# A change to a kernel

A Trainium2 kernel in raw Bass. Each change is traced through the code before it is run; then its result is given, and at the end why.

## The inputs

From the reference program:

~~~python
kernel_name = 'mk_rec_standalone_d1_rec_r8_0d486d'
~~~

The reference program's inputs, by name, type and shape:

~~~text
r_cont_features: float32 [1024, 20]
r_item_id: int32 [1024]
r_past_interactions: int32 [1024, 10]
r_price_rank: int32 [1024]
r_city: int32 [1024]
r_last_item: int32 [1024]
r_impression_index: int32 [1024]
r_past_interactions_sess: int32 [1024, 30]
r_past_actions_sess: int32 [1024, 30]
r_last_click_item: int32 [1024]
r_last_click_impression: int32 [1024]
r_last_interact_index: int32 [1024]
r_neighbor_prices: float32 [1024, 25]
r_city_platform: int32 [1024]
L0_rec_mask: bool [1024, 10]
L0_rec_emb_item: float32 [62500, 128]
L0_rec_emb_price: float32 [30, 128]
L0_rec_emb_city: float32 [6250, 128]
L0_rec_emb_imp: float32 [30, 128]
L0_rec_emb_act: float32 [10, 128]
L0_rec_emb_cp: float32 [7500, 128]
L0_rec_gru_wih0: float32 [2, 192, 256]
L0_rec_gru_whh0: float32 [2, 192, 64]
L0_rec_gru_bih0: float32 [2, 192]
L0_rec_gru_bhh0: float32 [2, 192]
L0_rec_gru_wih1: float32 [2, 192, 128]
L0_rec_gru_whh1: float32 [2, 192, 64]
L0_rec_gru_bih1: float32 [2, 192]
L0_rec_gru_bhh1: float32 [2, 192]
L0_rec_bn_g: float32 [1920]
L0_rec_bn_b: float32 [1920]
L0_rec_w1: float32 [1852, 1920]
L0_rec_b1: float32 [1852]
L0_rec_w2: float32 [256, 1920]
L0_rec_b2: float32 [256]
L0_rec_wout: float32 [256]
L0_rec_bout: float32 []
~~~

## The kernel

This version passes the check below. Parts that the changes do not touch are left out, as marked.

~~~python
from contextlib import ExitStack
import concourse.bass as bass
from concourse import mybir
ALU = mybir.AluOpType
ACT = mybir.ActivationFunctionType
F32 = mybir.dt.float32
F32R = mybir.dt.float32r
BF16 = mybir.dt.bfloat16
I32 = mybir.dt.int32
U32 = mybir.dt.uint32
P = 128
H = 64
T = 30
B = 1024
BT = B // P
C = 2
CW = B // C
PAIRS = T // 2
PEEL = 3
OWN = PAIRS - PEEL
NPAST = 10
STATS_END = T // 2 + 7
FT = 15
MT = 15
H1 = 1852
N2 = 256
EPS = 1e-5
V_ITEM, V_CITY, V_CP, V_PRICE, V_IMP, V_ACT = 62500, 6250, 7500, 30, 30, 10
SMALL = T + 4
G_ITEM, G_LAST, G_LCI, G_CITY, G_CP, G_POOL = range(6)
(X_PRICE, X_IMP, X_LCIMP, X_LII, X_ITEM, X_POOL, X_CITY, X_LAST, X_LCI, X_CP, X_INTER, X_ILAST, X_ILC, X_IMPL,
 X_SESS) = range(FT)
REFERENCE_TILES = (X_ITEM, X_POOL, X_PRICE, X_CITY, X_LAST, X_IMP, X_INTER, X_ILAST, X_SESS, X_LCI, X_LCIMP,
                   X_LII, X_ILC, X_IMPL, X_CP)
NS = 4
FD = FT - NS
NG = FT - 1
EARLY = 8
ROWS = 96
V_SMALL = 30
R_SECOND, R_CONT, R_CONT2, R_SUM2, R_NEIGH, R_SQ = 0, 1, 32, 64, 65, 96
N_CONT, N_NEIGH = 20, 25
def rec_kernel(nc, d, out):
    xT_dram = nc.dram_tensor("session_x_T", (T, P, B), F32, kind="Internal").ap()
    h0_dram = nc.dram_tensor("layer0_h_T", (T, P, B), F32, kind="Internal").ap()
    small_dram = nc.dram_tensor("small_ids", (SMALL, B), BF16, kind="Internal").ap()
    ctx = ExitStack()
    with ctx:
        def sb(name, shape, dt=F32):
            return ctx.enter_context(nc.sbuf_tensor(name, shape, dt))
        def sem(name):
            return ctx.enter_context(nc.semaphore(name))
        ident = sb("ident", [P, P])
        ones = sb("ones", [P, 1])
# ... lines 55 to 69 left out
        emb_n = sb("emb_n", [P, NS, V_SMALL])
# ... lines 71 to 76 left out
        prime = sb("prime", [1, 16])
        NCOL = T + NPAST + 5
# ... lines 79 to 81 left out
        other = sb("other", [P, B])
# ... lines 83 to 86 left out
        tmp = sb("tmp", [P, FT])
# ... lines 88 to 92 left out
        with nc.sbuf_tensor("XH", [P, FT, B], F32) as XH:
# ... lines 94 to 96 left out
        with ExitStack() as gru:
            def gb(name, shape, dt=F32):
                return gru.enter_context(nc.sbuf_tensor(name, shape, dt))
# ... lines 100 to 106 left out
            E = gb("E", [P, 6, BT, P])
# ... lines 108 to 110 left out
        y_lo = sb("y_lo", [P, B], F32R)
        w2_hi = sb("w2_hi", [P, N2], F32R)
        w2_lo = sb("w2_lo", [P, N2], F32R)
        x_hi = sb("x_hi", [P, FD, B], F32R)
        w_hi = sb("w_hi", [P, 2, FD, P], F32R)
        w_lo = sb("w_lo", [P, 2, FD, P], F32R)
        tab = sb("tab", [ROWS, 2, NS * P], BF16)
        tab_mid = sb("tab_mid", [V_SMALL, NS * P], BF16)
        sb("space", [P, 3 * P * 2])
        feat_oh = sb("feat_oh", [ROWS, NS, B], BF16)
        tab_rest = sb("tab_rest", [V_SMALL, 2, NS * P])
        xs = work[:, 0:4 * B].rearrange("p (par f b) -> p par f b", par=2, f=2)
        xe = work[:, 4 * B:8 * B].rearrange("p (par f b) -> p par f b", par=2, f=2)
        ring = work[:, 8 * B:12 * B].rearrange("p (par f t e) -> p par f t e", par=2, f=2, t=BT)
        gate_tiles = ([XH[:, k, :] for k in (9, 10, 11, 12)], [xe[:, k // 2, k % 2, :] for k in range(4)])
        r, z, n, zc = ([tiles[k].rearrange("p (c b) -> p c b", c=C) for tiles in gate_tiles] for k in range(4))
# ... lines 127 to 136 left out
        part = XH[0:V_ACT, 5, 0:3 * 6 * H // 2].bitcast(BF16).rearrange("p (k n) -> p k n", k=3)
        emb_rest = XH[0:30, 9, 0:2 * 2 * P].rearrange("p (k e n) -> p k e n", k=2, e=2)
        emb_part = XH[0:30, 10, 0:3 * P].bitcast(BF16).rearrange("p (k e n) -> p k e n", k=3, e=2)
        feat_rows = XH[0:ROWS, 4:6, :].rearrange("p a b -> p (a b)").bitcast(BF16).rearrange("p (k b) -> p k b", k=4)
        sum2 = h1[0:1, 0, :]
        h2 = h1
        y = other[0:1, :]
        ps = ctx.enter_context(nc.psum_tensor("ps", [P, 8, CW], F32))
        ps_r, ps_z, ps_xn = ps[:, 0:2, :], ps[:, 2:4, :], ps[:, 4:6, :]
        ps_t = ps[:, 7, :]
        def ps_hn(c, own):
            return ps[:, 6 + c * own, :]
        s_pre_w = sem("weights_loaded")
# ... lines 150 to 159 left out
        s_fpool = sem("past_column_pooled")
# ... lines 161 to 173 left out
        s_hhi, s_hlo, s_wsp = sem("h_high_part"), sem("h_low_part"), sem("recurrent_weights_split")
        s_max = sem("session_max")
        s_ft, s_fe = sem("feature_product"), [sem("feature_evacuated_by_act"), sem("feature_evacuated_by_dve")]
        s_frow = sem("feature_rows_loaded")
        s_foh = sem("feature_onehots")
        s_fx = sem("feature_norm_steps")
        s_stat = sem("feature_statistics")
        s_feat = sem("all_features_but_session")
        s_pw = sem("pool_feature_step")
        s_acc = sem("row_sums_accumulated")
        s_rows = sem("row_sums")
        s_sum = sem("sum_rows_placed")
        s_plo = sem("early_features_split")
        s_oth = sem("other_rows")
        s_c2 = sem("cont_squared")
        s_sqrt = sem("deviation")
# ... lines 190 to 196 left out
        s_embn = sem("small_tables_normalised")
        s_tp = sem("table_product")
        s_tab = sem("table_parts")
# ... lines 200 to 212 left out
        N_W = 20
        L1N = 2 * T
        def col(j):
            return ids_ok[:, j * BT:(j + 1) * BT]
        block = ctx.enter_context(nc.Block())
        @block.sync
        def _(sp):
# ... lines 220 to 222 left out
            for dst, src in ((ident[:], d["ident"]), (cmp_act[:], d["cmp_act"]), (cmp_emb[:], d["cmp_emb"]),
# ... lines 224 to 227 left out
                             (bn1[:], d["bn1"]), (bn2[:], d["bn2"]), (b1[:], d["b1"]), (b2[:], d["b2"])):
                sp.dma_start(dst, src).then_inc(s_pre_w, 16)
            sp.wait_ge(s_dve, 1)
            for l in range(2):
# ... lines 232 to 241 left out
            def load_x(S, par):
                sp.dma_start(xs[:, par, 0, :], xT_dram[S]).then_inc(s_xs[par], 16)
                sp.dma_start(xs[:, par, 1, :], xT_dram[T - 1 - S]).then_inc(s_xs[par], 16)
            def load_actions(S, par):
                sp.dma_start(act_rows[0:32, par, :], small_dram[S].partition_broadcast(32)).then_inc(s_ar[par], 16)
                sp.dma_start(act_rows[32:64, par, :], small_dram[T - 1 - S].partition_broadcast(32)).then_inc(s_ar[par], 16)
            def load1(S, par):
                sp.dma_start(xs[:, par, 0, :], h0_dram[S]).then_inc(s_xs[par], 16)
                sp.dma_start(xs[:, par, 1, :], h0_dram[T - 1 - S]).then_inc(s_xs[par], 16)
            def store_h(S):
                for c in range(C):
                    sp.wait_ge(s_h, 2 * S + c + 3)
                    sp.dma_start(h0_dram[S, 0:H, c * CW:(c + 1) * CW], h[0:H, c, :]).then_inc(s_hs[c], 16)
                    sp.dma_start(h0_dram[T - 1 - S, H:P, c * CW:(c + 1) * CW], h[H:P, c, :]).then_inc(s_hs[c], 16)
# ... lines 256 to 259 left out
            with sp.Fori(0, (T // 2 - PEEL) // 2) as i:
                for u in range(2):
                    S = i * 2 + u
# ... lines 263 to 283 left out
            with sp.Fori((T // 2 - PEEL) // 2, T // 2 - 1) as i:
                for u in range(2):
                    S = i * 2 + u
# ... lines 287 to 302 left out
            with sp.Fori(0, T // 2 - 1) as i:
                for u in range(2):
                    S = i * 2 + u
# ... lines 306 to 325 left out
        def _(pool):
            pool.wait_ge(s_idok, 3)
            def gather(dst, idx, table, done):
                pool.indirect_dma_start(dst, None, table,
                                        bass.IndirectOffsetOnAxis(ap=idx.bitcast(U32), axis=0)).then_inc(done, 16)
            def gather_pair(j, par, first=False):
                nc.gpsimd.tensor_copy(ids_now[:, par, :], ids_ok[:, bass.ds(j * (2 * BT), 2 * BT)]).then_inc(s_now, 1)
                pool.wait_ge(s_now, j + 1)
                pool.sem_inc(s_tick_pool, 1)
                for f in range(2):
                    for b in range(BT):
                        gather(ring[:, par, f, b, :], ids_now[:, par, f * BT + b:f * BT + b + 1], d["emb_item"],
                               s_gath[par])
# ... lines 339 to 350 left out
            def past_column(k):
                pool.wait_ge(s_fpool, k)
                nc.gpsimd.tensor_copy(ids_now[:, 1, 0:BT], ids_ok[:, bass.ds((k + T) * BT, BT)]).then_inc(s_fnow, 1)
                pool.wait_ge(s_fnow, k)
                pool.sem_inc(s_tick_pool, 1)
                for b in range(BT):
                    gather(ring[:, 0, 0, b, :], ids_now[:, 1, b:b + 1], d["emb_item"], s_fring)
# ... lines 358 to 365 left out
            G = nc.gpsimd
            steps = [0]
            def link(ins):
                ins.then_inc(s_pw, 1)
                steps[0] += 1
                pool.wait_ge(s_pw, steps[0])
# ... lines 372 to 399 left out
        def _(pe):
# ... lines 401 to 404 left out
            def transpose_quarter(q, par, w_gath, w_ev):
                if q == 0:
                    pe.wait_ge(s_gath[par], w_gath)
                pe.wait_ge(s_ev, w_ev)
                f, half = q // 2, q % 2
                for k in range(4):
                    last = nc.tensor.transpose(ps_t[:, k * P:(k + 1) * P], ring[:, par, f, 4 * half + k, :], ident[:])
                last.then_inc(s_t, 1)
            def x_product(l, c, par, N):
                pe.wait_ge(s_zc, N + 1)
                pe.wait_ge(s_t2, N + 1)
                for g, bank in enumerate((ps_r, ps_z, ps_xn)):
                    for f in range(2):
                        last = nc.tensor.matmul(bank[f * H:(f + 1) * H, c, :], wx[l][:, f, g, :],
                                                xs[:, par, f, c * CW:(c + 1) * CW], start=True,
                                                stop=(l == 1 and g == 2), skip_group_check=True)
                if l == 0:
                    for g, bank in enumerate((ps_r, ps_z, ps_xn)):
                        last = nc.tensor.matmul(bank[:, c, :], act_tab[:, g, :],
                                                onehot[:, par, c * CW:(c + 1) * CW], start=False, stop=(g == 2),
                                                skip_group_check=True)
                last.then_inc(s_px, 1)
            def h_product(l, c, N, own):
                def part(w, rhs, g, bank, start=False, stop=False):
                    return nc.tensor.matmul(bank, w[:, l, g, :], rhs[:, c, :], start=start, stop=stop,
                                            skip_group_check=True)
                pe.wait_ge(s_hhi, N + 1 + 2 * l)
                for w in (wh_lo, wh_hi):
                    part(w, h_hi, 0, ps_r[:, c, :])
                if not own:
                    pe.wait_ge(s_t1, N + 1)
                part(wh_lo, h_hi, 2, ps_hn(c, own), start=True)
                part(wh_hi, h_hi, 2, ps_hn(c, own))
                pe.wait_ge(s_hlo, N + 1 + 2 * l)
                part(wh_hi, h_lo, 0, ps_r[:, c, :], stop=True).then_inc(s_pr, 1)
                part(wh_hi, h_lo, 2, ps_hn(c, own), stop=True).then_inc(s_phn, 1)
                for w in (wh_lo, wh_hi):
                    part(w, h_hi, 1, ps_z[:, c, :])
                part(wh_hi, h_lo, 1, ps_z[:, c, :], stop=True).then_inc(s_pz, 1)
            for j in range(PEEL):
                for q in range(4):
# ... lines 446 to 448 left out
            with pe.Fori(0, (T // 2 - PEEL) // 2) as i:
                for u in range(2):
                    S = i * 2 + u
# ... lines 452 to 463 left out
            pe.wait_ge(s_ev, 4 * PAIRS + 1)
            pe.wait_ge(s_t1, 2 * OWN + 1)
            with pe.Fori((T // 2 - PEEL) // 2, T // 2) as i:
                for u in range(2):
                    S = i * 2 + u
                    pe.wait_ge(s_xs[u], (i + 1) * 32)
                    pe.wait_ge(s_oh, S + 1)
                    for c in range(C):
                        x_product(0, c, u, S * 2 + c)
                        h_product(0, c, S * 2 + c, 1)
            pe.wait_ge(s_fgath, 16 * BT * 5)
            pe.wait_ge(s_fpool, NPAST)
            pe.wait_ge(s_foh, 1)
            pe.wait_ge(s_h, 2 * T + 2)
            for k, (slot, x) in enumerate(FEATURES):
                if k >= 4:
                    pe.wait_ge(s_fe[k % 2], (k - 4) // 2 + 1)
                for half in range(2):
                    bank = ps[:, 2 * (k % 4) + half, :]
                    if k < 6:
                        for q in range(4):
                            last = nc.tensor.transpose(bank[:, q * P:(q + 1) * P], E[:, slot, 4 * half + q, :], ident[:])
                    else:
                        last = nc.tensor.matmul(bank, emb_tab[:, slot, :], feat_oh[:, k - 6, half * CW:(half + 1) * CW],
# ... lines 488 to 491 left out
            with pe.Fori(T // 2, T) as i:
                for u in range(2):
                    S = i * 2 + u
                    pe.wait_ge(s_xs[u], (i + 1) * 32)
                    for c in range(C):
                        x_product(1, c, u, S * 2 + c)
                        h_product(1, c, S * 2 + c, 1)
            def table_product(par, w_w1, w_m1e):
                pe.wait_ge(s_w1[par], w_w1)
                pe.wait_ge(s_m1e, w_m1e)
                for t in range(NS):
                    last = nc.tensor.matmul(ps[0:V_SMALL, 4 + 2 * par, t * P:(t + 1) * P], emb_n[:, t, :],
                                            w1r[:, par, t, :], start=True, stop=True)
                last.then_inc(s_tp, 1)
            def feature_products(par, half, k):
                bank, cols = ps[:, 4 + 2 * par + half, :], slice(half * CW, (half + 1) * CW)
                for w, x in ((w_lo, x_hi), (w_hi, x_lo), (w_hi, x_hi)):
                    nc.tensor.matmul(bank, w[:, par, k, :], x[:, k, cols], start=(k == 0 and w is w_lo), stop=False,
                                     skip_group_check=True)
            def onehot_products(par, half):
                for t in range(NS):
                    last = nc.tensor.matmul(ps[:, 4 + 2 * par + half, :], tab[:, par, t * P:(t + 1) * P],
                                            feat_oh[:, t, half * CW:(half + 1) * CW], start=False, stop=(t == NS - 1),
                                            skip_group_check=True)
                last.then_inc(s_m1, 1)
            def dense1(m, par, w_w1, w_m1e):
                pe.wait_ge(s_lo, m + 1)
                pe.wait_ge(s_tab, 6 * m + 6)
                for half in range(2):
                    for k in range(FD):
                        feature_products(par, half, k)
                    onehot_products(par, half)
                    if half == 0:
                        table_product(1 - par, w_w1, w_m1e)
            def dense2(n, start=False, stop=False):
                pe.wait_ge(s_ylo, n + 1)
                for w, x in ((w2_lo, y_hi), (w2_hi, y_lo), (w2_hi, y_hi)):
                    for m2 in range(2):
                        for half in range(2):
                            last = nc.tensor.matmul(ps[:, 2 * m2 + half, :], w[:, m2 * P:(m2 + 1) * P],
                                                    x[:, half * CW:(half + 1) * CW], start=(start and w is w2_lo),
                                                    stop=(stop and w is w2_hi and x is y_hi), skip_group_check=True)
                last.then_inc(s_m2, 1)
            pe.wait_ge(s_embn, 1)
            pe.wait_ge(s_max, 2 * T + 2)
            table_product(0, 16, 2)
            table_product(1, 16, 2)
            pe.wait_ge(s_acc, 1)
            for k in range(2):
                for half in range(2):
                    last = nc.tensor.matmul(ps[0:1, 2 * k + half, :], ones[:], acc[:, k, half * CW:(half + 1) * CW],
                                            start=True, stop=True)
            last.then_inc(s_rows, 1)
            pe.wait_ge(s_lo, 1)
            for k in range(FD):
                if k < EARLY:
                    pe.wait_ge(s_plo, k + 1)
                else:
                    pe.wait_ge(s_app, k - EARLY + 1)
                for half in range(2):
                    if k == 0 and half == 0:
                        pe.wait_ge(s_tab, 6)
                    feature_products(0, half, k)
            for half in range(2):
                onehot_products(0, half)
            dense2(1, start=True)
            with pe.Fori(0, MT // 2) as i:
                for u in range(2):
                    m = i * 2 + u
                    dense1(m + 1, 1 - u, i * 16 + 32, m * 2 + 4)
# ... lines 562 to 570 left out
        def _(act):
            act.wait_ge(s_pre_w, 16 * N_W)
            act.wait_ge(s_dve, 5)
            def evacuate(j, q, par):
                act.wait_ge(s_t, j * 4 + q + 1)
                nc.scalar.activation(xe[:, par, q // 2, (q % 2) * CW:(q % 2 + 1) * CW], ps_t, ACT.Copy).then_inc(s_ev, 1)
            def store_pair(j, par):
                act.wait_ge(s_ev, j * 4 + 5)
                act.dma_start(xT_dram[j], xe[:, par, 0, :]).then_inc(s_xd[par], 16)
                act.dma_start(xT_dram[T - 1 - j], xe[:, par, 1, :]).then_inc(s_xd[par], 16)
            def gates(l, c, N):
                act.wait_ge(s_pr, N + 1)
                nc.scalar.activation(r[l][:, c, :], ps_r[:, c, :], ACT.Sigmoid, bias=brz[:, l, 0:1]).then_inc(s_r, 1)
                act.wait_ge(s_pz, N + 1)
                nc.scalar.activation(z[l][:, c, :], ps_z[:, c, :], ACT.Sigmoid, bias=brz[:, l, 1:2]).then_inc(s_z, 1)
                nc.scalar.activation(zc[l][:, c, :], ps_z[:, c, :], ACT.Sigmoid, bias=brz_neg[:, l, 1:2], scale=-1.0)\
                    .then_inc(s_zc, 1)
            def new(l, c, N):
                act.wait_ge(s_t2, N + 3)
                nc.scalar.activation(n[l][:, c, :], t_buf[:, c, :], ACT.Tanh, bias=bih[:, l, 2:3]).then_inc(s_n, 1)
            def high(l, c, N):
                act.wait_ge(s_h, N + 3 + 2 * l)
                nc.scalar.activation(h_hi[:, c, :], h[:, c, :], ACT.Copy).then_inc(s_hhi, 1)
            nc.scalar.activation(y[:, 0:1], ones[0:1, :], ACT.Sigmoid)
            for j in range(PEEL):
                if j >= 2:
                    act.wait_ge(s_xd[j % 2], 32 * (j // 2) + 1)
                for q in range(4):
                    evacuate(j, q, j % 2)
                store_pair(j, j % 2)
            with act.Fori(0, (T // 2 - PEEL) // 2) as i:
                for u in range(2):
                    S = i * 2 + u
# ... lines 604 to 615 left out
                    high(0, 1, S * 2 + 1)
            def chain_steps(l, first, end):
                with act.Fori(first, end) as i:
                    for u in range(2):
                        for c in range(C):
                            gates(l, c, i * 4 + 2 * u + c)
                            new(l, c, i * 4 + 2 * u + c)
                            high(l, c, i * 4 + 2 * u + c)
# ... lines 624 to 626 left out
                bk = 2 * (k % 4)
                nc.scalar.activation(XH[:, FEATURES[k][1], :], ps[:, bk:bk + 2, :].rearrange("p a b -> p (a b)"),
                                     ACT.Copy).then_inc(s_fe[0], 1)
            act.wait_ge(s_xd[0], 32 * 8 + 1)
            act.wait_ge(s_xd[1], 32 * 7 + 1)
            chain_steps(1, T // 2, STATS_END)
            act.wait_ge(s_oth, 80)
            nc.scalar.activation(other[R_CONT2:R_CONT2 + N_CONT, :], other[R_CONT2:R_CONT2 + N_CONT, :], ACT.Square)\
                .then_inc(s_c2, 1)
            act.wait_ge(s_fx, 2)
            nc.scalar.activation(tmp[:, 0:NG], tmp[:, 0:NG], ACT.Sqrt).then_inc(s_sqrt, 1)
            chain_steps(1, STATS_END, T)
            act.wait_ge(s_max, 2 * T + 2)
            def split_hi(m, par, w_w1, w_m1):
                act.wait_ge(s_w1[par], w_w1)
                if w_m1 is not None:
                    act.wait_ge(s_m1, w_m1)
                nc.scalar.activation(w_hi[:, par], w1r[:, par, NS:FT], ACT.Copy).then_inc(s_hi, 1)
            split_hi(0, 0, 16, None)
            act.wait_ge(s_plo, EARLY + 1)
            for k in range(EARLY, FD):
                if k == FD - 1:
                    act.wait_ge(s_fx, 9)
                    nc.scalar.activation(tmp[:, NG:FT], tmp[:, NG:FT], ACT.Sqrt).then_inc(s_sqrt, 1)
                    act.wait_ge(s_fx, 13)
                    nc.scalar.activation(XH[:, X_SESS, :], XH[:, X_SESS, :], ACT.Identity, bias=std[:, NG:FT],
                                         scale=ac[:, 0, NG:FT]).then_inc(s_nact, 1)
                    act.wait_ge(s_nact, 1)
                nc.scalar.activation(x_hi[:, k, :], XH[:, NS + k, :], ACT.Copy).then_inc(s_xhi, 1)
            act.wait_ge(s_rows, 1)
            nc.scalar.activation(sum2, ps[0:1, 0:2, :].rearrange("p a b -> p (a b)"), ACT.Square).then_inc(s_sum, 1)
            nc.scalar.activation(other[R_SQ:R_SQ + 1, :], ps[0:1, 2:4, :].rearrange("p a b -> p (a b)"), ACT.Copy)\
                .then_inc(s_sum, 1)
            split_hi(1, 1, 16, None)
            def deviation(par, w_bn):
                act.wait_ge(s_bn, w_bn)
                nc.scalar.activation(fold2[:, par, 0:1], fold2[:, par, 0:1], ACT.Sqrt).then_inc(s_dev, 1)
            def second_high(n, src):
                act.wait_ge(s_norm, n)
                act.sem_inc(s_tick_act, 1)
                if not isinstance(n, int) or n > 1:
                    act.wait_ge(s_m2, n - 1)
                nc.scalar.activation(y_hi[:], src, ACT.Copy).then_inc(s_yhi, 1)
            def relu1(m, par):
                act.wait_ge(s_ylo, m + 1)
                for half in range(2):
                    act.wait_ge(s_m1, m * 2 + half + 1)
                    act.sem_inc(s_tick_act, 1)
                    nc.scalar.activation(h1[:, par, half * CW:(half + 1) * CW], ps[:, 4 + 2 * par + half, :], ACT.Relu,
                                         bias=b1[:, bass.ds(m, 1)]).then_inc(s_m1e, 1)
                deviation(par, m * 7 + 10)
# ... lines 678 to 696 left out
        def _(dve):
            V = nc.vector
# ... lines 699 to 710 left out
            V.memset(prime[:, 1:2], 0.0).then_inc(s_t1, 1)
            V.memset(prime[:, 2:3], 0.0).then_inc(s_ev, 1)
            for c in range(C):
                V.memset(prime[:, 6 + c:7 + c], 0.0).then_inc(s_hs[c], 1)
                V.memset(prime[:, 10 + c:11 + c], 0.0).then_inc(s_m1e, 1)
                V.memset(prime[:, 8 + c:9 + c], 0.0).then_inc(s_xd[c], 1)
            V.memset(prime[:, 5:6], 0.0).then_inc(s_fpool, 1)
            V.memset(prime[:, 3:4], 0.0).then_inc(s_px, 2)
            V.memset(prime[:, 13:14], 0.0).then_inc(s_ylo, 1)
            V.memset(XH[:, X_SESS, :], -3.0e38).then_inc(s_max, 2)
            dve.wait_ge(s_ids, 48)
# ... lines 722 to 743 left out
            dve.wait_ge(s_dve, 3)
            V.tensor_scalar(brz_neg[:], brz[:], -1.0, None, ALU.mult).then_inc(s_dve, 2)
            dve.wait_ge(s_tabps, 1)
            count = [5]
            def link(ins):
                ins.then_inc(s_dve, 1)
                count[0] += 1
                dve.wait_ge(s_dve, count[0])
            for parts, rest, src in ((part, part_rest, ps_hn(0, 0)[0:V_ACT, 0:384]), (emb_part, emb_rest, emb_s[:])):
# ... lines 753 to 756 left out
                link(V.tensor_copy(parts[:, 2], rest[:, 1]))
            V.memset(prime[:, 4:5], 0.0).then_inc(s_tabps, 1)
            def build_onehot(S, par, w_rows):
                dve.wait_ge(s_ar[par], w_rows)
                dve.wait_ge(s_px, S * 2)
                V.tensor_scalar(onehot[:, par, :], act_rows[:, par, :], cmp_act[:], None, ALU.is_equal).then_inc(s_oh, 1)
            def cell(l, c, N, w_store, own=1):
                dve.wait_ge(s_r, N + 1)
                dve.wait_ge(s_phn, N + 1)
                V.scalar_tensor_tensor(t_buf[:, c, :], ps_hn(c, own), bhh[:, l, 2:3], r[l][:, c, :], ALU.add, ALU.mult)\
                    .then_inc(s_t1, 1)
                dve.wait_ge(s_t1, N + 2)
                V.tensor_tensor(t_buf[:, c, :], t_buf[:, c, :], ps_xn[:, c, :], ALU.add).then_inc(s_t2, 1)
                dve.wait_ge(s_z, N + 1)
                V.tensor_tensor(zh[:, c, :], z[l][:, c, :], h[:, c, :], ALU.mult).then_inc(s_zh, 1)
                dve.wait_ge(s_zh, N + 1)
                dve.wait_ge(s_zc, N + 3)
                dve.wait_ge(s_n, N + 1)
                V.tensor_tensor(n[l][:, c, :], n[l][:, c, :], zc[l][:, c, :], ALU.mult).then_inc(s_m, 1)
                dve.wait_ge(s_m, N + 1)
                if w_store is not None:
                    dve.wait_ge(s_hs[c], w_store)
                V.tensor_tensor(h[:, c, :], n[l][:, c, :], zh[:, c, :], ALU.add).then_inc(s_h, 1)
            def low(l, c, N):
                dve.wait_ge(s_hhi, N + 3 + 2 * l)
                V.tensor_tensor(h_lo[:, c, :], h[:, c, :], h_hi[:, c, :], ALU.subtract).then_inc(s_hlo, 1)
            build_onehot(0, 0, 32)
            def past_max(k):
                dve.wait_ge(s_fring, (k + 1) * (16 * BT))
                dve.wait_ge(s_fpool, k)
                V.tensor_tensor(E[:, G_POOL], E[:, G_POOL], ring[:, 0, 0], ALU.max).then_inc(s_fpool, 1)
            with dve.Fori(0, OWN // 2) as i:
                for u in range(2):
                    S = i * 2 + u
                    cell(0, 0, S * 2, S * 32 + 1, 0)
                    build_onehot(S + 1, (u + 1) % 2, (i + (u + 1) // 2 + 1) * 32)
                    low(0, 0, S * 2)
                    cell(0, 1, S * 2 + 1, S * 32 + 1, 0)
                    low(0, 1, S * 2 + 1)
            with dve.Fori(OWN // 2, T // 2 - 1) as i:
                for u in range(2):
                    S = i * 2 + u
                    cell(0, 0, S * 2, S * 32 + 1)
                    build_onehot(S + 1, (u + 1) % 2, (i + (u + 1) // 2 + 1) * 32)
                    low(0, 0, S * 2)
                    cell(0, 1, S * 2 + 1, S * 32 + 1)
                    low(0, 1, S * 2 + 1)
                past_max(i - (T // 2 - NPAST))
            dve.wait_ge(s_frow, 64)
            dve.wait_ge(s_t, 4 * PAIRS)
            V.tensor_scalar(feat_oh[:, :, :], feat_rows[:, :, :], cmp_emb[:], None, ALU.is_equal).then_inc(s_foh, 1)
            cell(0, 0, 2 * (T - 2), 32 * (T - 2) + 1)
            build_onehot(T - 1, 1, 32 * (T // 2))
            low(0, 0, 2 * (T - 2))
            cell(0, 1, 2 * (T - 2) + 1, 32 * (T - 2) + 1)
            low(0, 1, 2 * (T - 2) + 1)
            for c in range(C):
                cell(0, c, 2 * (T - 1) + c, 32 * (T - 1) + 1)
                low(0, c, 2 * (T - 1) + c)
            past_max(NPAST - 1)
            for k in range(1, 10, 2):
                dve.wait_ge(s_ft, k + 1)
                bk = 2 * (k % 4)
                V.tensor_copy(XH[:, FEATURES[k][1], :], ps[:, bk:bk + 2, :].rearrange("p a b -> p (a b)"))\
                    .then_inc(s_fe[1], 1)
            for c in range(C):
                dve.wait_ge(s_hs[c], 32 * T + 1)
            dve.wait_ge(s_hlo, 2 * T + 2)
            V.memset(h[:], 0.0).then_inc(s_h, 2)
            V.memset(h_hi[:].bitcast(F32), 0.0).then_inc(s_hhi, 2)
            V.memset(h_lo[:].bitcast(F32), 0.0).then_inc(s_hlo, 2)
            def cell_max(c, N):
                cell(1, c, N, None)
                dve.wait_ge(s_h, N + 5)
                dve.wait_ge(s_max, N - (2 * T - 2))
                V.tensor_tensor(XH[:, X_SESS, c * CW:(c + 1) * CW], XH[:, X_SESS, c * CW:(c + 1) * CW],
                                h[:, c, :], ALU.max).then_inc(s_max, 1)
                low(1, c, N)
            def chain_steps(first, end, with_stats):
                with dve.Fori(first, end) as i:
                    for u in range(2):
                        for c in range(C):
                            cell_max(c, i * 4 + 2 * u + c)
                            if with_stats:
                                k = i * 2 + (u - T)
                                V.bn_stats(st[:, bass.ds(k, 1), c, :], XH[:, bass.ds(k, 1), c * CW:(c + 1) * CW])
            dve.wait_ge(s_fe[0], 5)
            chain_steps(T // 2, T // 2 + 3, True)
            dve.wait_ge(s_feat, 1)
            chain_steps(T // 2 + 3, STATS_END, True)
            def fold(a, b, at, w_sqrt):
                dve.wait_ge(s_fx, at)
                V.tensor_scalar(tmp[:, a:b], mv1[:, a:b, 1], EPS, None, ALU.add).then_inc(s_fx, 1)
                dve.wait_ge(s_sqrt, w_sqrt)
                V.reciprocal(std[:, a:b], tmp[:, a:b]).then_inc(s_fx, 1)
                dve.wait_ge(s_fx, at + 2)
                V.tensor_tensor(ac[:, 0, a:b], std[:, a:b], bn1[:, 0, a:b], ALU.mult).then_inc(s_fx, 1)
                dve.wait_ge(s_fx, at + 3)
                V.tensor_tensor(ac[:, 1, a:b], ac[:, 0, a:b], mv1[:, a:b, 0], ALU.mult).then_inc(s_fx, 1)
                dve.wait_ge(s_fx, at + 4)
                V.tensor_tensor(std[:, a:b], bn1[:, 1, a:b], ac[:, 1, a:b], ALU.subtract).then_inc(s_fx, 1)
            V.memset(prime[:, 14:15], 0.0).then_inc(s_stat, 1)
            dve.wait_ge(s_stat, 1)
            for k in range(NG):
                last = V.bn_aggr(mv1[:, k, :], st[:, k, :, :].rearrange("p a b -> p (a b)"))
            last.then_inc(s_fx, 1)
            fold(0, NG, 1, 1)
            chain_steps(STATS_END, T, False)
            def split_lo(m, par, w_m1):
                if w_m1 is not None:
                    dve.wait_ge(s_m1, w_m1)
                dve.wait_ge(s_hi, m + 1)
                V.tensor_tensor(w_lo[:, par], w1r[:, par, NS:FT], w_hi[:, par], ALU.subtract).then_inc(s_lo, 1)
            def normalise(par, m, src, col, at):
                for half in range(2):
                    if m is not None:
                        dve.wait_ge(s_m1e, m * 2 + half + 3)
                    last = V.bn_stats(st2[:, par, half, :], src[:, half * CW:(half + 1) * CW])
                last.then_inc(s_bn, 1)
                dve.wait_ge(s_bn, at + 1)
                dve.sem_inc(s_tick_dve, 1)
                V.bn_aggr(mv2[:, par, :], st2[:, par].rearrange("p a b -> p (a b)")).then_inc(s_bn, 1)
                dve.wait_ge(s_bn, at + 2)
                V.tensor_scalar(fold2[:, par, 0:1], mv2[:, par, 1:2], EPS, None, ALU.add).then_inc(s_bn, 1)
                dve.wait_ge(s_dev, 1 if m is None else m + 2)
                V.reciprocal(fold2[:, par, 1:2], fold2[:, par, 0:1]).then_inc(s_bn, 1)
                dve.wait_ge(s_bn, at + 4)
                V.tensor_tensor(fold2[:, par, 2:3], fold2[:, par, 1:2], bn2[:, 0, col], ALU.mult).then_inc(s_bn, 1)
                dve.wait_ge(s_bn, at + 5)
                V.tensor_tensor(fold2[:, par, 3:4], fold2[:, par, 2:3], mv2[:, par, 0:1], ALU.mult).then_inc(s_bn, 1)
                dve.wait_ge(s_bn, at + 6)
                V.tensor_tensor(fold2[:, par, 4:5], bn2[:, 1, col], fold2[:, par, 3:4], ALU.subtract).then_inc(s_bn, 1)
                dve.wait_ge(s_bn, at + 7)
                V.tensor_scalar(src, src, fold2[:, par, 2:3], fold2[:, par, 4:5], ALU.mult, ALU.add).then_inc(s_norm, 1)
            def tables(m, par, w_m1):
                def step(k, ins):
                    ins.then_inc(s_tab, 1)
                    dve.wait_ge(s_tab, m * 6 + k)
                    dve.sem_inc(s_tick_dve, 1)
                dve.wait_ge(s_tp, m + 1)
                dve.sem_inc(s_tick_dve, 1)
                if w_m1 is not None:
                    dve.wait_ge(s_m1, w_m1)
                src = ps[0:V_SMALL, 4 + 2 * par, :]
                step(1, V.tensor_copy(tab[0:V_SMALL, par, :], src))
                step(2, V.tensor_tensor(tab_rest[:, 0, :], src, tab[0:V_SMALL, par, :], ALU.subtract))
                step(3, V.tensor_copy(tab_mid[:], tab_rest[:, 0, :]))
                V.tensor_copy(tab[32:32 + V_SMALL, par, :], tab_mid[:]).then_inc(s_tab, 1)
                step(5, V.tensor_tensor(tab_rest[:, 1, :], tab_rest[:, 0, :], tab_mid[:], ALU.subtract))
                V.tensor_copy(tab[64:64 + V_SMALL, par, :], tab_rest[:, 1, :]).then_inc(s_tab, 1)
            def second_low(n, slot, w_w2, src):
                dve.wait_ge(s_w2[slot], w_w2)
                dve.sem_inc(s_tick_dve, 1)
                if not isinstance(n, int) or n > 1:
                    dve.wait_ge(s_m2, n - 1)
                V.tensor_copy(w2_hi[:], w2r[:, slot, :]).then_inc(s_w2hi, 1)
                dve.wait_ge(s_yhi, n)
                V.tensor_tensor(y_lo[:], src, y_hi[:], ALU.subtract)
                dve.wait_ge(s_w2hi, n)
                V.tensor_tensor(w2_lo[:], w2r[:, slot, :], w2_hi[:], ALU.subtract).then_inc(s_ylo, 1)
            dve.wait_ge(s_max, 2 * T + 2)
            split_lo(0, 0, None)
            for half in range(2):
                last = V.bn_stats(st[:, X_SESS, half, :], XH[:, X_SESS, half * CW:(half + 1) * CW])
            last.then_inc(s_fx, 1)
            dve.wait_ge(s_fx, 7)
            V.bn_aggr(mv1[:, X_SESS, :], st[:, X_SESS].rearrange("p a b -> p (a b)")).then_inc(s_fx, 1)
            fold(NG, FT, 8, 2)
            dve.wait_ge(s_rows, 1)
            V.memset(tab[:], 0.0).then_inc(s_embn, 1)
            dve.wait_ge(s_embn, 2)
            tables(0, 0, None)
            for k in range(EARLY, FD):
                dve.wait_ge(s_xhi, k - EARLY + 1)
                V.tensor_tensor(x_lo[:, k, :], XH[:, NS + k, :], x_hi[:, k, :], ALU.subtract).then_inc(s_app, 1)
            dve.wait_ge(s_sum, 2)
            V.tensor_copy(other[R_SUM2:R_SUM2 + 1, :], sum2).then_inc(s_sum, 1)
            V.tensor_tensor(other[R_SECOND:R_SECOND + 1, :], sum2, ps[0:1, 2:4, :].rearrange("p a b -> p (a b)"),
                            ALU.subtract).then_inc(s_sum, 1)
# ... lines 936 to 940 left out
            tables(1, 1, None)
            dve.wait_ge(s_c2, 2)
            normalise(0, None, other[:], slice(MT, MT + 1), 0)
            second_low(1, 2, 16, other[:])
# ... lines 945 to 947 left out
                    normalise(u, m, h1[:, u, :], bass.ds(m, 1), m * 7 + 7)
                    second_low(m + 2, u, (i + 1) * 16, h1[:, u, :])
                    split_lo(m + 2, u, m * 2 + 2)
                    tables(m + 2, u, m * 2 + 2)
            normalise(0, MT - 1, h1[:, 0, :], slice(MT - 1, MT), 7 * MT)
            second_low(MT + 1, 0, 16 * (MT // 2 + 1), h1[:, 0, :])
FEATURES = ((G_ITEM, X_ITEM), (G_POOL, X_POOL), (G_LAST, X_LAST), (G_LCI, X_LCI), (G_CITY, X_CITY), (G_CP, X_CP),
            (0, X_PRICE), (1, X_IMP), (1, X_LCIMP), (1, X_LII))
def kernel(**a):
    import numpy as np
    import concourse.bacc as bacc
    from concourse import mybir
    from concourse.bass_utils import run_bass_kernel_spmd
    v = {k: np.asarray(x) for k, x in a.items()}
    def w(name):
        return v["L0_rec_" + name]
    def tiles(x):
        x = x.reshape(B, -1)
        return x.reshape(BT, P, -1).transpose(1, 2, 0)
# ... lines 967 to 975 left out
    def wih(x):
        return x.transpose(2, 0, 1).reshape(x.shape[2], 2, 3, H)
    def gates(x0, x1):
        return np.stack([x.reshape(2, 3, H).transpose(0, 2, 1).reshape(P, 3) for x in (x0, x1)], axis=1)
    def other(x, axis):
        x = np.moveaxis(x, axis, 0)
        res = np.zeros((MT * P + P,) + x.shape[1:], x.dtype)
        res[0:H1] = x[N_CONT:N_CONT + H1]
        o = MT * P
        e = N_CONT + H1
        res[o + R_CONT:o + R_CONT + N_CONT] = x[0:N_CONT]
        for k, dst in enumerate((R_SUM2, R_SQ, R_SECOND)):
            res[o + dst] = x[e + k]
        res[o + R_CONT2:o + R_CONT2 + N_CONT] = x[e + 3:e + 3 + N_CONT]
        res[o + R_NEIGH:o + R_NEIGH + N_NEIGH] = x[e + 3 + N_CONT:]
        return res
# ... lines 992 to 1029 left out
    aps = {k: nc.dram_tensor("in_" + k, x.shape, mybir.dt.from_np(x.dtype), kind="ExternalInput").ap()
           for k, x in arrays.items()}
    out = nc.dram_tensor("out", (1, B), F32, kind="ExternalOutput").ap()
# ... lines 1033 to 1036 left out
~~~

## The check

Each version is built for the chip and then run in the instruction-level simulator with its race detector on. The run must end, and the outputs must be finite and agree with the reference within bounds. A version can fail by a data race, a semaphore race, a deadlock, NaN or inf, wrong values, a read of memory that it has not written, or a refusal by the build. The simulator fills memory that was never written with NaN and refuses most reads of bytes that still belong to an earlier tile.

## Change 1, to the kernel above

~~~diff
--- before.py
+++ after.py
@@ -114,10 +114,10 @@
         x_hi = sb("x_hi", [P, FD, B], F32R)
         w_hi = sb("w_hi", [P, 2, FD, P], F32R)
         w_lo = sb("w_lo", [P, 2, FD, P], F32R)
+        sb("space", [P, 6 * P * 2])
+        feat_oh = sb("feat_oh", [ROWS, NS, B], BF16)
         tab = sb("tab", [ROWS, 2, NS * P], BF16)
         tab_mid = sb("tab_mid", [V_SMALL, NS * P], BF16)
-        sb("space", [P, 3 * P * 2])
-        feat_oh = sb("feat_oh", [ROWS, NS, B], BF16)
         tab_rest = sb("tab_rest", [V_SMALL, 2, NS * P])
         xs = work[:, 0:4 * B].rearrange("p (par f b) -> p par f b", par=2, f=2)
         xe = work[:, 4 * B:8 * B].rearrange("p (par f b) -> p par f b", par=2, f=2)
@@ -140,7 +140,7 @@
         feat_rows = XH[0:ROWS, 4:6, :].rearrange("p a b -> p (a b)").bitcast(BF16).rearrange("p (k b) -> p k b", k=4)
         sum2 = h1[0:1, 0, :]
         h2 = h1
-        y = other[0:1, :]
+        y = tab_rest[0:1].rearrange("p a b -> p (a b)")
         ps = ctx.enter_context(nc.psum_tensor("ps", [P, 8, CW], F32))
         ps_r, ps_z, ps_xn = ps[:, 0:2, :], ps[:, 2:4, :], ps[:, 4:6, :]
         ps_t = ps[:, 7, :]
@@ -472,12 +472,13 @@
                         x_product(0, c, u, S * 2 + c)
                         h_product(0, c, S * 2 + c, 1)
             pe.wait_ge(s_fgath, 16 * BT * 5)
-            pe.wait_ge(s_fpool, NPAST)
             pe.wait_ge(s_foh, 1)
             pe.wait_ge(s_h, 2 * T + 2)
             for k, (slot, x) in enumerate(FEATURES):
                 if k >= 4:
                     pe.wait_ge(s_fe[k % 2], (k - 4) // 2 + 1)
+                if slot == G_POOL and k < 6:
+                    pe.wait_ge(s_fpool, NPAST)
                 for half in range(2):
                     bank = ps[:, 2 * (k % 4) + half, :]
                     if k < 6:
@@ -496,11 +497,12 @@
                     for c in range(C):
                         x_product(1, c, u, S * 2 + c)
                         h_product(1, c, S * 2 + c, 1)
-            def table_product(par, w_w1, w_m1e):
+            def table_product(par, w_w1, w_m1e, bank=None):
+                bank = 4 + 2 * par if bank is None else bank
                 pe.wait_ge(s_w1[par], w_w1)
                 pe.wait_ge(s_m1e, w_m1e)
                 for t in range(NS):
-                    last = nc.tensor.matmul(ps[0:V_SMALL, 4 + 2 * par, t * P:(t + 1) * P], emb_n[:, t, :],
+                    last = nc.tensor.matmul(ps[0:V_SMALL, bank, t * P:(t + 1) * P], emb_n[:, t, :],
                                             w1r[:, par, t, :], start=True, stop=True)
                 last.then_inc(s_tp, 1)
             def feature_products(par, half, k):
@@ -534,8 +536,7 @@
                 last.then_inc(s_m2, 1)
             pe.wait_ge(s_embn, 1)
             pe.wait_ge(s_max, 2 * T + 2)
-            table_product(0, 16, 2)
-            table_product(1, 16, 2)
+            table_product(0, 16, 2, 6)
             pe.wait_ge(s_acc, 1)
             for k in range(2):
                 for half in range(2):
@@ -549,9 +550,9 @@
                 else:
                     pe.wait_ge(s_app, k - EARLY + 1)
                 for half in range(2):
-                    if k == 0 and half == 0:
-                        pe.wait_ge(s_tab, 6)
                     feature_products(0, half, k)
+            pe.wait_ge(s_tab, 6)
+            table_product(1, 16, 2)
             for half in range(2):
                 onehot_products(0, half)
             dense2(1, start=True)
@@ -591,7 +592,7 @@
             def high(l, c, N):
                 act.wait_ge(s_h, N + 3 + 2 * l)
                 nc.scalar.activation(h_hi[:, c, :], h[:, c, :], ACT.Copy).then_inc(s_hhi, 1)
-            nc.scalar.activation(y[:, 0:1], ones[0:1, :], ACT.Sigmoid)
+            nc.scalar.activation(prime[:, 15:16], ones[0:1, :], ACT.Sigmoid)
             for j in range(PEEL):
                 if j >= 2:
                     act.wait_ge(s_xd[j % 2], 32 * (j // 2) + 1)
@@ -635,6 +636,7 @@
                 .then_inc(s_c2, 1)
             act.wait_ge(s_fx, 2)
             nc.scalar.activation(tmp[:, 0:NG], tmp[:, 0:NG], ACT.Sqrt).then_inc(s_sqrt, 1)
+            nc.scalar.activation(prime[:, 15:16], ones[0:1, :], ACT.Sigmoid)
             chain_steps(1, STATS_END, T)
             act.wait_ge(s_max, 2 * T + 2)
             def split_hi(m, par, w_w1, w_m1):
@@ -760,15 +762,18 @@
                 dve.wait_ge(s_ar[par], w_rows)
                 dve.wait_ge(s_px, S * 2)
                 V.tensor_scalar(onehot[:, par, :], act_rows[:, par, :], cmp_act[:], None, ALU.is_equal).then_inc(s_oh, 1)
-            def cell(l, c, N, w_store, own=1):
+            def head(l, c, N, own=1):
                 dve.wait_ge(s_r, N + 1)
                 dve.wait_ge(s_phn, N + 1)
                 V.scalar_tensor_tensor(t_buf[:, c, :], ps_hn(c, own), bhh[:, l, 2:3], r[l][:, c, :], ALU.add, ALU.mult)\
                     .then_inc(s_t1, 1)
+            def cell(l, c, N, w_store, extra=None):
                 dve.wait_ge(s_t1, N + 2)
                 V.tensor_tensor(t_buf[:, c, :], t_buf[:, c, :], ps_xn[:, c, :], ALU.add).then_inc(s_t2, 1)
                 dve.wait_ge(s_z, N + 1)
                 V.tensor_tensor(zh[:, c, :], z[l][:, c, :], h[:, c, :], ALU.mult).then_inc(s_zh, 1)
+                if extra is not None:
+                    extra()
                 dve.wait_ge(s_zh, N + 1)
                 dve.wait_ge(s_zc, N + 3)
                 dve.wait_ge(s_n, N + 1)
@@ -785,34 +790,35 @@
                 dve.wait_ge(s_fring, (k + 1) * (16 * BT))
                 dve.wait_ge(s_fpool, k)
                 V.tensor_tensor(E[:, G_POOL], E[:, G_POOL], ring[:, 0, 0], ALU.max).then_inc(s_fpool, 1)
-            with dve.Fori(0, OWN // 2) as i:
-                for u in range(2):
-                    S = i * 2 + u
-                    cell(0, 0, S * 2, S * 32 + 1, 0)
-                    build_onehot(S + 1, (u + 1) % 2, (i + (u + 1) // 2 + 1) * 32)
-                    low(0, 0, S * 2)
-                    cell(0, 1, S * 2 + 1, S * 32 + 1, 0)
-                    low(0, 1, S * 2 + 1)
-            with dve.Fori(OWN // 2, T // 2 - 1) as i:
-                for u in range(2):
-                    S = i * 2 + u
-                    cell(0, 0, S * 2, S * 32 + 1)
-                    build_onehot(S + 1, (u + 1) % 2, (i + (u + 1) // 2 + 1) * 32)
-                    low(0, 0, S * 2)
-                    cell(0, 1, S * 2 + 1, S * 32 + 1)
-                    low(0, 1, S * 2 + 1)
-                past_max(i - (T // 2 - NPAST))
+            def chain_steps0(first, end, own, with_past=False):
+                with dve.Fori(first, end) as i:
+                    for u in range(2):
+                        S = i * 2 + u
+                        cell(0, 0, S * 2, S * 32 + 1)
+                        head(0, 1, S * 2 + 1, own)
+                        low(0, 0, S * 2)
+                        build_onehot(S + 1, (u + 1) % 2, (i + (u + 1) // 2 + 1) * 32)
+                        cell(0, 1, S * 2 + 1, S * 32 + 1)
+                        head(0, 0, S * 2 + 2, own)
+                        low(0, 1, S * 2 + 1)
+                    if with_past:
+                        past_max(i - (T // 2 - NPAST + 1))
+            head(0, 0, 0, 0)
+            chain_steps0(0, OWN // 2, 0)
+            chain_steps0(OWN // 2, OWN // 2 + 1, 1)
+            chain_steps0(OWN // 2 + 1, T // 2 - 1, 1, with_past=True)
+            past_max(NPAST - 2)
             dve.wait_ge(s_frow, 64)
             dve.wait_ge(s_t, 4 * PAIRS)
             V.tensor_scalar(feat_oh[:, :, :], feat_rows[:, :, :], cmp_emb[:], None, ALU.is_equal).then_inc(s_foh, 1)
-            cell(0, 0, 2 * (T - 2), 32 * (T - 2) + 1)
-            build_onehot(T - 1, 1, 32 * (T // 2))
-            low(0, 0, 2 * (T - 2))
-            cell(0, 1, 2 * (T - 2) + 1, 32 * (T - 2) + 1)
-            low(0, 1, 2 * (T - 2) + 1)
-            for c in range(C):
-                cell(0, c, 2 * (T - 1) + c, 32 * (T - 1) + 1)
-                low(0, c, 2 * (T - 1) + c)
+            N_LAST = 2 * T - 1
+            for N in range(N_LAST - 3, N_LAST + 1):
+                cell(0, N % 2, N, 32 * (N // 2) + 1)
+                if N < N_LAST:
+                    head(0, (N + 1) % 2, N + 1)
+                low(0, N % 2, N)
+                if N == N_LAST - 3:
+                    build_onehot(T - 1, 1, 32 * (T // 2))
             past_max(NPAST - 1)
             for k in range(1, 10, 2):
                 dve.wait_ge(s_ft, k + 1)
@@ -825,25 +831,28 @@
             V.memset(h[:], 0.0).then_inc(s_h, 2)
             V.memset(h_hi[:].bitcast(F32), 0.0).then_inc(s_hhi, 2)
             V.memset(h_lo[:].bitcast(F32), 0.0).then_inc(s_hlo, 2)
-            def cell_max(c, N):
-                cell(1, c, N, None)
+            def cell_max(c, N, stats=None, last=False):
+                cell(1, c, N, None, stats)
+                if not last:
+                    head(1, 1 - c, N + 1)
+                low(1, c, N)
                 dve.wait_ge(s_h, N + 5)
                 dve.wait_ge(s_max, N - (2 * T - 2))
                 V.tensor_tensor(XH[:, X_SESS, c * CW:(c + 1) * CW], XH[:, X_SESS, c * CW:(c + 1) * CW],
                                 h[:, c, :], ALU.max).then_inc(s_max, 1)
-                low(1, c, N)
-            def chain_steps(first, end, with_stats):
+            def chain_steps1(first, end, with_stats):
                 with dve.Fori(first, end) as i:
                     for u in range(2):
                         for c in range(C):
-                            cell_max(c, i * 4 + 2 * u + c)
-                            if with_stats:
-                                k = i * 2 + (u - T)
+                            k = i * 2 + (u - T)
+                            def stats():
                                 V.bn_stats(st[:, bass.ds(k, 1), c, :], XH[:, bass.ds(k, 1), c * CW:(c + 1) * CW])
+                            cell_max(c, i * 4 + 2 * u + c, stats if with_stats else None)
+            head(1, 0, 2 * T)
             dve.wait_ge(s_fe[0], 5)
-            chain_steps(T // 2, T // 2 + 3, True)
+            chain_steps1(T // 2, T // 2 + 3, True)
             dve.wait_ge(s_feat, 1)
-            chain_steps(T // 2 + 3, STATS_END, True)
+            chain_steps1(T // 2 + 3, STATS_END, True)
             def fold(a, b, at, w_sqrt):
                 dve.wait_ge(s_fx, at)
                 V.tensor_scalar(tmp[:, a:b], mv1[:, a:b, 1], EPS, None, ALU.add).then_inc(s_fx, 1)
@@ -861,7 +870,9 @@
                 last = V.bn_aggr(mv1[:, k, :], st[:, k, :, :].rearrange("p a b -> p (a b)"))
             last.then_inc(s_fx, 1)
             fold(0, NG, 1, 1)
-            chain_steps(STATS_END, T, False)
+            chain_steps1(STATS_END, T - 1, False)
+            for N in range(4 * T - 4, 4 * T):
+                cell_max(N % 2, N, None, N == 4 * T - 1)
             def split_lo(m, par, w_m1):
                 if w_m1 is not None:
                     dve.wait_ge(s_m1, w_m1)
@@ -888,7 +899,7 @@
                 V.tensor_tensor(fold2[:, par, 4:5], bn2[:, 1, col], fold2[:, par, 3:4], ALU.subtract).then_inc(s_bn, 1)
                 dve.wait_ge(s_bn, at + 7)
                 V.tensor_scalar(src, src, fold2[:, par, 2:3], fold2[:, par, 4:5], ALU.mult, ALU.add).then_inc(s_norm, 1)
-            def tables(m, par, w_m1):
+            def tables(m, par, w_m1, bank=None):
                 def step(k, ins):
                     ins.then_inc(s_tab, 1)
                     dve.wait_ge(s_tab, m * 6 + k)
@@ -897,7 +908,7 @@
                 dve.sem_inc(s_tick_dve, 1)
                 if w_m1 is not None:
                     dve.wait_ge(s_m1, w_m1)
-                src = ps[0:V_SMALL, 4 + 2 * par, :]
+                src = ps[0:V_SMALL, 4 + 2 * par if bank is None else bank, :]
                 step(1, V.tensor_copy(tab[0:V_SMALL, par, :], src))
                 step(2, V.tensor_tensor(tab_rest[:, 0, :], src, tab[0:V_SMALL, par, :], ALU.subtract))
                 step(3, V.tensor_copy(tab_mid[:], tab_rest[:, 0, :]))
@@ -915,6 +926,7 @@
                 dve.wait_ge(s_w2hi, n)
                 V.tensor_tensor(w2_lo[:], w2r[:, slot, :], w2_hi[:], ALU.subtract).then_inc(s_ylo, 1)
             dve.wait_ge(s_max, 2 * T + 2)
+            V.memset(tab[:], 0.0).then_inc(s_embn, 1)
             split_lo(0, 0, None)
             for half in range(2):
                 last = V.bn_stats(st[:, X_SESS, half, :], XH[:, X_SESS, half * CW:(half + 1) * CW])
@@ -922,10 +934,8 @@
             dve.wait_ge(s_fx, 7)
             V.bn_aggr(mv1[:, X_SESS, :], st[:, X_SESS].rearrange("p a b -> p (a b)")).then_inc(s_fx, 1)
             fold(NG, FT, 8, 2)
-            dve.wait_ge(s_rows, 1)
-            V.memset(tab[:], 0.0).then_inc(s_embn, 1)
             dve.wait_ge(s_embn, 2)
-            tables(0, 0, None)
+            tables(0, 0, None, 6)
             for k in range(EARLY, FD):
                 dve.wait_ge(s_xhi, k - EARLY + 1)
                 V.tensor_tensor(x_lo[:, k, :], XH[:, NS + k, :], x_hi[:, k, :], ALU.subtract).then_inc(s_app, 1)
@@ -951,7 +961,7 @@
                     tables(m + 2, u, m * 2 + 2)
             normalise(0, MT - 1, h1[:, 0, :], slice(MT - 1, MT), 7 * MT)
             second_low(MT + 1, 0, 16 * (MT // 2 + 1), h1[:, 0, :])
-FEATURES = ((G_ITEM, X_ITEM), (G_POOL, X_POOL), (G_LAST, X_LAST), (G_LCI, X_LCI), (G_CITY, X_CITY), (G_CP, X_CP),
+FEATURES = ((G_ITEM, X_ITEM), (G_LAST, X_LAST), (G_LCI, X_LCI), (G_CITY, X_CITY), (G_CP, X_CP), (G_POOL, X_POOL),
             (0, X_PRICE), (1, X_IMP), (1, X_LCIMP), (1, X_LII))
 def kernel(**a):
     import numpy as np
~~~

### Trace

1. Hunks in order.
- SBUF order: `space` grows from 3072 to 6144 B and moves ahead; `tab`, `tab_mid` now follow `feat_oh`.
- `y` becomes a view of `tab_rest`.
- PE features: the `s_fpool` wait moves to the G_POOL entry.
- `table_product` takes a bank; the first call uses bank 6; the second moves behind the feature products, after `s_tab` 6.
- ACT warm-up writes `prime[:, 15:16]`; a second such write follows the Sqrt.
- DVE `cell` splits into `head` and `cell`; layer 0 loops, `past_max` indices and layer 1 `cell_max` are rewritten.
- `tables` takes a bank. `V.memset(tab[:])` with its `s_embn` increment moves from behind `s_rows` to just behind `s_max`.
- FEATURES: G_POOL moves from k=1 to k=5.

2. SBUF addresses, counted from the end of `w_lo`. Before: tab 2·512·2 = 2048, tab_mid 1024, space 3072, so `feat_oh` starts at 6144. After: space 6144, so `feat_oh` again starts at 6144. It is written while E is still live, and its place is unchanged. `tab` now lies at 14336 to 16384, tab_mid to 17408, tab_rest to 21504. Growth is 3072 B; the total cannot be formed, since lines 55 to 110 are partly left out.

3. `y = tab_rest[0:1]...` is [1, 1024] fp32, 2·512 elements, so it fits. Its last other users are the DVE steps of the last `tables`, which stand ahead of the last `normalise` and `second_low`. The final dense2 needs `s_ylo` from that `second_low`. The final writer of `y` is left out. No conflict shows.

4. `prime[:, 15:16]`: prime is [1, 16], so column 15 is in range. Printed DVE memsets use columns 1 to 11, 13 and 14 and 4. ACT writes it after `act.wait_ge(s_dve, 5)`, which is behind the startup memsets. Nothing printed reads it.

5. Split of `cell`: can `head(N+1)` ahead of `low(N)` deadlock? It waits `s_r` and `s_phn` N+2. `h_product(N+1)` waits `s_hhi` N+2 and `s_hlo` N+2; with two primed, `s_hlo` N+2 means low(N-1), already issued. ACT reaches gates(N+1) after high(N), which needs h(N), written in `cell(N)`. No cycle in the printed loops; the first-phase PE and ACT bodies are partly left out.

6. Bank of `head`: S=11 issues `head(0, 0, 24, 0)`; `ps_hn(0, own)` is bank 6 for either `own`. c=1 at N=23 uses bank 6 and at N=25 bank 7, as PE does (`own`=1 from S=12). `pe.wait_ge(s_t1, 25)` needs heads 0 to 23; head 23 precedes cell 23, so it is met. With `own`=0, PE waits `s_t1` N+1, that is head(N-1), before overwriting bank 6. `t_buf[c]` is overwritten at head(N+1) after `s_n` of N-1 was waited for. These hold.

7. Layer 0 tail: chain_steps0 ends with S=27 and head(56). The tail does cell 56, head 57, low 56, build_onehot(29); cell 57, head 58; cell 58, head 59; cell 59. x_product 57 needs `s_oh` 29, given by onehots 0 to 28. x_product 58 needs 30, and that onehot is built before head 58 waits. Stores: 32·(56//2)+1 equals the old 32·28+1.

8. `past_max`: i=7..13 gives k=1..7, then 8, then 9. `s_fpool` goes from the primed 1 to 10. PE waits for 10 at k=5, and DVE issues past_max(9) before evacuating k=1. No cycle.

9. FEATURES: ACT now writes XH 9 (layer 0's `r`) at k=4. Is the last head done? PE waited `s_h` 62, so cell 59, and head 59 before it, are done. XH 4 and 5 held `feat_rows`, closed by `s_foh`. Whether Pool counts `s_fe` by entry is in left-out lines.

10. Layer 1: N=60 to 111 in the loop (i=15..27 in two pieces plus 22..28 after the fold), in fact up to T-1=29 exclusive, so up to N=115; the peeled 116 to 119 finish it, and the last takes no head. `head(1, 0, 60)` writes only `t_buf`. `s_max` ends at 62. All stats k=0..13 are taken by i=21.

11. Bank 6 for the first table: after `s_max` 62 nothing of the recurrence reads it. Row sums use banks 0 to 3, feature products 4 and 5. The second product goes to 4+2·1=6 after `s_tab` 6, when `tables(0, 0, None, 6)` has read it. DVE's x_lo loop stands before `tables(1, 1, None)`, so PE gets its `s_app` counts.

12. `s_embn`. PE: `pe.wait_ge(s_embn, 1)` and then `table_product`, which reads `emb_n`. DVE: `V.memset(tab[:], 0.0).then_inc(s_embn, 1)` then `dve.wait_ge(s_embn, 2)`. So exactly one other increment announces the normalised tables. The printed DVE and ACT code between the first `fold` and this point does not make it; normalising needs `ac`/`std`, so it stems from a left-out part, most likely Pool's lines 372 to 399.

13. Before the change, the memset stood behind `dve.wait_ge(s_rows, 1)`. PE increments `s_rows` only after passing the `s_embn` 1 wait, so only the tables' increment could meet that wait. That removed block carried an order.

14. Now what orders the DVE increment behind the other one, or behind the PE wait? DVE waits `s_max` 62, which is its own count. Cells 88 to 119 wait on ACT and PE recurrence semaphores; none of those waits on the normalised tables. `s_feat` was earlier than `fold`, so cannot carry it. `s_fx`, `s_sqrt` are ACT and DVE steps. `s_plo` is not waited for by DVE. PE reaches `s_embn` 1 after its last `h_product`, which does not order it ahead of the DVE memset.

15. Hence the memset can bring `s_embn` to 1 with the tables unfinished, and PE's wait passes on it. `table_product(0)` would then read `emb_n` unordered. In practice the tables may finish many steps earlier, so values can be right, but the wait of 1 can be met by either of two unordered increments.

16. Weighing: recurrence, banks and addresses hold on printed lines. The `s_embn` wait is open on every run as an ordering fault, with a data race on `emb_n` only as its consequence. The semaphore race is expected as the first report. The remaining doubt is the left-out writer.

Verdict before the run: it fails with a semaphore race (chance of passing: 14 in 100).

### Result

The version deadlocked.

~~~text
DeadlockException: Deadlock detected!
simulate(): machine quiescent with 30 timeline(s) still parked — deadlock:
  core 0 I-1166: parked on SemWait { wait: SyncWait { sync_type: semaphore, id: 147, ant_name: Some("feature_norm_steps"), wait_mode: sem_ge_imm, wait_value: Some(6), wait_reg: None }, receive_overhead_ns: 35 }
  core 0 I-1730: parked on SemWait { wait: SyncWait { sync_type: semaphore, id: 139, ant_name: Some("h_low_part"), wait_mode: sem_ge_reg, wait_value: None, wait_reg: Some("PE_tmp_1722") }, receive_overhead_ns: 29 }
[cut]
~~~

## Trying a fix

The message, cut after two waits, shows I-1166 at `s_fx` 6, likely Pool, and I-1730, PE, at `s_hlo`. Step 5 overlooks the seam at STATS_END = 22. `cell_max` for N=87 now issues `head(1, 0, 88)`, which waits `s_r` 89. ACT gives that in `gates` 88, behind `act.wait_ge(s_fx, 2)`; DVE raises `s_fx` only behind that head. `low` 87 is stuck too, so PE likely waits `s_hlo` 92 for N=89. The line `head(1, 1 - c, N + 1)` sets this off. Head 88 must follow `fold(0, NG, 1, 1)`; splitting ACT's loop instead would touch more. The `s_embn` fault of steps 12 to 15 lies further on: PE must count both increments.

~~~diff
--- before.py
+++ after.py
@@ -535,5 +535,5 @@
                                                     stop=(stop and w is w2_hi and x is y_hi), skip_group_check=True)
                 last.then_inc(s_m2, 1)
-            pe.wait_ge(s_embn, 1)
+            pe.wait_ge(s_embn, 2)
             pe.wait_ge(s_max, 2 * T + 2)
             table_product(0, 16, 2, 6)
@@ -841,5 +841,5 @@
                 V.tensor_tensor(XH[:, X_SESS, c * CW:(c + 1) * CW], XH[:, X_SESS, c * CW:(c + 1) * CW],
                                 h[:, c, :], ALU.max).then_inc(s_max, 1)
-            def chain_steps1(first, end, with_stats):
+            def chain_steps1(first, end, with_stats, tail=False):
                 with dve.Fori(first, end) as i:
                     for u in range(2):
@@ -848,10 +848,12 @@
                             def stats():
                                 V.bn_stats(st[:, bass.ds(k, 1), c, :], XH[:, bass.ds(k, 1), c * CW:(c + 1) * CW])
-                            cell_max(c, i * 4 + 2 * u + c, stats if with_stats else None)
+                            cell_max(c, i * 4 + 2 * u + c, stats if with_stats else None,
+                                     tail and u == 1 and c == 1)
             head(1, 0, 2 * T)
             dve.wait_ge(s_fe[0], 5)
             chain_steps1(T // 2, T // 2 + 3, True)
             dve.wait_ge(s_feat, 1)
-            chain_steps1(T // 2 + 3, STATS_END, True)
+            chain_steps1(T // 2 + 3, STATS_END - 1, True)
+            chain_steps1(STATS_END - 1, STATS_END, True, True)
             def fold(a, b, at, w_sqrt):
                 dve.wait_ge(s_fx, at)
@@ -871,4 +873,5 @@
             last.then_inc(s_fx, 1)
             fold(0, NG, 1, 1)
+            head(1, 0, 4 * STATS_END)
             chain_steps1(STATS_END, T - 1, False)
             for N in range(4 * T - 4, 4 * T):
~~~

Cell 87 and `low` 87 finish without a later gate, `fold` raises `s_fx` to 6 around ACT's Sqrt, and head 88 then finds `s_r` 89. Heads 0 to 88 and the primed count give `s_t1` 90, which cell 88 waits for. DVE's memset needs only `s_max` 62, so PE's wait for `s_embn` 2 adds no cycle. The risk is a left-out increment of `s_embn`, or a race past the old stop. A pass is likelier than not. Chance of passing: 77 in 100.

The patched version passed the check.

The run confirms that moving head 88 behind `fold` ends the deadlock; nothing was run on a chip. "Head 88 must follow" is too strong: ACT's `gates` 88 could instead precede its `s_fx` wait. So is "PE must count both increments": a separate semaphore for the memset would do. The `s_embn` hunk rests on a left-out increment, untested alone, and adds PE's wait for the memset. Given up: one look-ahead at the seam.

## Why change 1 failed

The rule comes from the code: two in-order queues block for good when each one's wait needs an increment queued behind the other's wait. Before the change, the first step of cell 88 stood inside its own `cell`, behind `fold`, so ACT's Sqrt was served before DVE asked for the next gate. The two waits that close the cycle, ACT's for `s_fx` 2 and DVE's for `s_r` 89, are not in the printed part of the message; they follow from the printed code. A chip would hang too, as the Trainium skill's page on debugging hangs names unsatisfiable semaphore waits as a cause (not run).

The trace in hindsight. Step 5 asked the right question, whether `head(N+1)` can deadlock, but took `gates(N+1)` to follow high(N) with nothing between, which is not so in layer 1 after N = 87. Step 10 then went over layer 1, noted that "`head(1, 0, 60)` writes only `t_buf`" and never asked what the look-ahead head waits for at STATS_END. Its "i=15..27 in two pieces" is a miscount as well: the two pieces cover i=15..21, N=60 to 87. Setting `act.wait_ge(s_fx, 2)` beside `dve.wait_ge(s_r, N + 1)` there would have shown the cycle.

Step 14 noted that cells 88 to 119 wait on ACT, and that `s_fx` and `s_sqrt` are ACT and DVE steps, without joining the two facts.

The race on `s_embn` named in steps 12 to 15 is plausible: a wait for 1 can be met by either of two increments that nothing printed orders. It lies behind the deadlock, so step 16's ranking was wrong, as was its claim that the recurrence holds on printed lines. No run shows it, and in the patched version PE waits for both.

To carry over. When a wait-bearing step is moved ahead in its queue, for example into the previous loop iteration, check it against every break in the partner engine's loop: if the increment that the step needs lies past the gap, what that engine waits for in the gap must not be queued behind the moved step.
